# A change to a kernel

A Trainium2 kernel in raw Bass. Each change is traced through the code before it is run; then its result is given, and at the end why.

## The inputs

From the reference program:

~~~python
kernel_name = 'mk_macaron_d1_jaxref_r8_6e2d94'
~~~

The reference program's inputs, by name, type and shape:

~~~text
L0_attn_x: float32 [1, 2048, 128]
L0_attn_norm1_w: float32 [128]
L0_attn_norm1_b: float32 [128]
L0_attn_norm2_w: float32 [128]
L0_attn_norm2_b: float32 [128]
L0_attn_wq: float32 [128, 128]
L0_attn_wk: float32 [128, 128]
L0_attn_wv: float32 [128, 128]
L0_attn_wo: float32 [128, 128]
L0_attn_w1: float32 [512, 128]
L0_attn_b1: float32 [512]
L0_attn_w2: float32 [128, 512]
L0_attn_b2: float32 [128]
L0_attn_ls1: float32 [128]
L0_attn_ls2: float32 [128]
L0_ffn_Wr: float32 [128, 8]
L0_ffn_Wu: float32 [7, 128, 512]
L0_ffn_Wg: float32 [7, 128, 512]
L0_ffn_Wd: float32 [7, 512, 128]
L0_ffn_Wu_s: float32 [128, 512]
L0_ffn_Wg_s: float32 [128, 512]
L0_ffn_Wd_s: float32 [512, 128]
~~~

## The kernel

This version passes the check below. Parts that the changes do not touch are left out, as marked.

~~~python
import numpy as np
import concourse.bass as bass
from concourse import mybir
from contextlib import ExitStack
fp32 = mybir.dt.float32
bf16 = mybir.dt.bfloat16
u32 = mybir.dt.uint32
i32 = mybir.dt.int32
ALU = mybir.AluOpType
ACT = mybir.ActivationFunctionType
AX = mybir.AxisListType
P = 128
# ... lines 13 to 15 left out
CH = 4
# ... lines 17 to 19 left out
NE = 8
# ... lines 21 to 24 left out
HEADS = 16
HD = D // HEADS
WINDOW = 125
NEG = -1e30
class Chain:
    def __init__(self, eng, sem):
        self.eng, self.sem, self.n = eng, sem, 0
    def mark(self, ins):
        self.n += 1
        ins.then_inc(self.sem, 1)
        return self.n
    def link(self, ins):
        self.eng.wait_ge(self.sem, self.mark(ins))
class Consts:
    IDENT = 0
    BEFORE = IDENT + P
    IOTA8 = BEFORE + P
    KTILE = IOTA8 + NE
    ITILE = KTILE + NT
    HALF = ITILE + NS * (NX - 1)
    WIDTH = HALF + NT
def const_tables():
    c = np.zeros((P, Consts.WIDTH), np.float32)
    r = np.arange(P)
    c[:, Consts.IDENT:Consts.IDENT + P] = np.eye(P)
    c[:, Consts.BEFORE:Consts.BEFORE + P] = r[:, None] < r[None, :]
    c[:, Consts.IOTA8:Consts.IOTA8 + NE] = np.arange(NE) - NE
    c[:, Consts.KTILE:Consts.KTILE + NT] = np.arange(NT) * P
    c[:, Consts.ITILE:Consts.HALF] = np.repeat(np.arange(NS), NX - 1)
    c[:, Consts.HALF:] = -0.5
    inv = (1.0 / np.float32(10000.0) ** (np.arange(0, HD, 2, dtype=np.float32) / HD)).astype(np.float32)
    ang = np.outer(np.arange(SEQ, dtype=np.float32), inv).astype(np.float32)
    ang = np.concatenate([ang, ang], axis=1)
    sign = np.where(np.arange(HD) < HD // 2, -1.0, 1.0)
    cos = np.repeat(np.cos(ang).T, HEADS, axis=0).astype(np.float32)
    sin = np.repeat((np.sin(ang) * sign).T, HEADS, axis=0).astype(np.float32)
# ... lines 61 to 67 stand in the diff
        def sem(name):
            return ctx.enter_context(nc.semaphore(f"{tag}_shared_{name}"))
        self.W, self.hT, self.x_sb, self.pU, self.pG, self.pY, self.sg = W, hT, x_sb, pU, pG, pY, sg
        self.lo, self.n, self.steps = lo, hi - lo, (hi - lo) * HC
        self.bufs = min(2, hi - lo)
        self.aT = ctx.enter_context(nc.sbuf_tensor(f"{tag}_shared_aT", [P, self.bufs * HC, 512], fp32))
        self.up_done = sem("up_done")
        self.silu_done = sem("silu_done")
        self.a_ready = sem("a_ready")
        self.down_done = sem("down_done")
        self.added = sem("added")
    def rows(self, c):
        return slice(512 * (self.lo + c), 512 * (self.lo + c) + 512)
    def pe_up(self, pe, k):
        c, j = divmod(k, HC)
        if k >= 2:
            pe.wait_ge(self.a_ready, k - 1)
        pe.matmul(self.pG[k % 2], self.W.Wgs[:, P * j:P * j + P], self.hT[:, self.rows(c)], start=True, stop=True)
        pe.matmul(self.pU[k % 2], self.W.Wus[:, P * j:P * j + P], self.hT[:, self.rows(c)], start=True,
                  stop=True).then_inc(self.up_done, 1)
    def pe_down(self, pe, c):
        pe.wait_ge(self.a_ready, HC * c + HC)
        if c >= 1:
            pe.wait_ge(self.added, c)
        b = HC * (c % self.bufs)
        for t in range(CH):
            for j in range(HC):
                last = pe.matmul(self.pY[:, P * t:P * t + P], self.aT[:, b + j, P * t:P * t + P], self.W.Wds[:, j, :],
# ... lines 96 to 109 left out
    def dve_add(self, dve, c):
        dve.wait_ge(self.down_done, c + 1)
        x = self.x_sb[:, CH * (self.lo + c):CH * (self.lo + c) + CH, :]
        dve.scalar_tensor_tensor(x, self.pY.rearrange("p (t d) -> p t d", d=D), 0.5, x, ALU.mult, ALU.add
                                 ).then_inc(self.added, 1)
# ... lines 115 to 122 left out
def moe(nc, C, W, x_sb, z, tag, x_in, x_out):
# ... lines 124 to 126 left out
    with ctx:
        def sb(name, shape, dt=fp32):
            return ctx.enter_context(nc.sbuf_tensor(f"{tag}_{name}", shape, dt))
        def sem(name):
            return ctx.enter_context(nc.semaphore(f"{tag}_{name}"))
# ... lines 132 to 150 left out
        base = sb("base", [P, NE])
# ... lines 152 to 287 left out
        def _(dve):
# ... lines 289 to 293 left out
            def statistics(g):
# ... lines 295 to 298 left out
                ch.link(last)
                for t in range(CH * g, CH * g + CH):
                    last = dve.bn_aggr(mv[:, t, :], stats[:, t, :])
                ch.link(last)
                dve.tensor_scalar(mv[:, CH * g:CH * g + CH, 1], mv[:, CH * g:CH * g + CH, 1], EPS, None,
                                  ALU.add).then_inc(s_vareps, 1)
            def normalize(g):
                dve.wait_ge(s_rstd, g - NORM_FROM + 1)
                for t in range(CH * g, CH * g + CH):
                    dve.tensor_scalar(h[:, t, :], x_sb[:, t, :], mv[:, t, 0:1], rstd[:, t:t + 1],
                                      ALU.subtract, ALU.mult).then_inc(s_h, 1)
# ... lines 310 to 316 left out
            ch.link(dve.tensor_reduce(top[:, :], plog, AX.X, ALU.max))
            dve.tensor_tensor(lg[:, :, :], plog, top[:, :].unsqueeze(2).to_broadcast([P, NT, NE]),
                              ALU.subtract).then_inc(s_ex_in, 1)
            dve.wait_ge(s_ex_in, 1)
            ch.link(dve.tensor_scalar(cnt[:, :, :].rearrange("p e t -> p (e t)"),
                                      lg[:, :, :].rearrange("p t e -> p (t e)"), 0.0, -float(NE),
                                      ALU.is_ge, ALU.mult))
            cand = cnt[:, :, :].rearrange("p e t -> p (e t)").rearrange("p (t e) -> p t e", e=NE)
            iota = C.c[:, Consts.IOTA8:Consts.IOTA8 + NE].unsqueeze(1).to_broadcast([P, NT, NE])
            ch.link(dve.tensor_tensor(cand, cand, iota, ALU.add))
            ch.link(dve.tensor_reduce(top[:, :], cand, AX.X, ALU.min))
            ch.link(dve.tensor_scalar(top[:, :], top[:, :], float(NE), None, ALU.add))
            dve.tensor_tensor(onehot[:, 0:NT, :], iota, top[:, :].unsqueeze(2).to_broadcast([P, NT, NE]),
                              ALU.is_equal).then_inc(s_oh, 1)
            dve.wait_ge(s_ex, 1)
            ch.link(dve.tensor_reduce(prob[:, :], ex[:, :, :], AX.X, ALU.add))
            ch.link(dve.reciprocal(prob[:, :], prob[:, :]))
# ... lines 334 to 337 left out
            ch.link(dve.tensor_copy(tiles[:, :], ranks[:, NT, :]))
            ch.link(dve.tensor_tensor(cnt[:, :, :], tiles[:, :].unsqueeze(2).to_broadcast([P, NE, NT]),
                                      C.c[:, Consts.KTILE:Consts.KTILE + NT].unsqueeze(1).to_broadcast([P, NE, NT]),
                                      ALU.is_gt))
            ch.link(dve.tensor_reduce(tiles[:, :], cnt[:, :, :], AX.X, ALU.add))
            ch.link(dve.tensor_tensor_scan(ends[:, :], ones8[:, :], tiles[:, :], 0.0, ALU.mult, ALU.add))
            ch.link(dve.tensor_tensor(base[:, :], ends[:, :], tiles[:, :], ALU.subtract))
            ch.link(dve.tensor_scalar(base[:, :], base[:, :], float(P), None, ALU.mult))
            ch.link(dve.memset(base[:, NX:NE], float(PAST)))
            ch.link(dve.tensor_tensor(ex[:, :, :], ranks[:, 0:NT, :],
                                      base[:, :].unsqueeze(1).to_broadcast([P, NT, NE]), ALU.add))
            ch.link(dve.tensor_tensor(ex[:, :, :], ex[:, :, :], onehot[:, 0:NT, :], ALU.mult))
            ch.link(dve.tensor_reduce(slot[:, :], ex[:, :, :], AX.X, ALU.add))
            dve.tensor_copy(put_at[:, :], slot[:, :]).then_inc(s_put_at, 1)
            ch.link(dve.tensor_scalar(get_at[:, :], slot[:, :], float(PAST), None, ALU.min))
            ch.link(dve.tensor_tensor(past[:, :, :],
                                      C.c[0:1, Consts.ITILE:Consts.HALF].rearrange("p (i e) -> p i e", e=NX - 1),
                                      ends[0:1, 0:NX - 1].unsqueeze(1).to_broadcast([1, NS, NX - 1]), ALU.is_ge))
            ch.link(dve.tensor_reduce(eidf[:, :], past[:, :, :], AX.X, ALU.add))
# ... lines 357 to 372 left out
            def combine(g):
                dve.wait_ge(gathered[g], 16 * CH)
                dve.wait_ge(shared.added, g + 1)
                for t in range(CH * g, CH * g + CH):
                    dve.scalar_tensor_tensor(x_sb[:, t, :], z[:, t, :], prob[:, t:t + 1], x_sb[:, t, :],
                                             ALU.mult, ALU.add).then_inc(combined, 1)
# ... lines 379 to 391 left out
        def _(pe):
            ident = C.c[:, Consts.IDENT:Consts.IDENT + P]
            if first:
                pe.wait_ge(C.s_const, 16)
                pe.wait_ge(C.s_bits, 3)
# ... lines 397 to 431 left out
            def rank():
# ... lines 433 to 435 left out
                for s in range(NT):
                    last = pe.matmul(R[:, NE * (s + 1):].rearrange("p (t e) -> p t e", e=NE), C.ones[:, :],
                                     onehot[:, s, :].unsqueeze(1).to_broadcast([P, NT - s, NE]),
# ... lines 439 to 485 left out
            pe.wait_ge(shared.added, FRONT)
# ... lines 487 to 496 left out
                expert_aT(i)
                if i >= 1:
                    expert_down(i - 1)
            expert_down(NS - 1)
            for k in range(FRONT_STEPS, shared.steps):
                shared.pe_up(pe, k)
                if k % HC == 1:
                    pe.wait_ge(e_y, NS)
                    shared.pe_down(pe, k // HC - 1)
            pe.wait_ge(e_y, NS)
            shared.pe_down(pe, shared.n - 1)
def layer_norm(dve, ch, src, stats, mv, dst, s_var, s_rstd, rstd, lo, hi, nth, s_done=None):
    for t in range(lo, hi):
        last = dve.bn_stats(stats[:, t, :], src[:, t, :])
    ch.link(last)
    for t in range(lo, hi):
        last = dve.bn_aggr(mv[:, t, :], stats[:, t, :])
    ch.link(last)
    dve.tensor_scalar(mv[:, lo:hi, 1], mv[:, lo:hi, 1], EPS, None, ALU.add).then_inc(s_var, 1)
    dve.wait_ge(s_rstd, nth + 1)
    for t in range(lo, hi):
        last = dve.tensor_scalar(dst[:, t, :], src[:, t, :], mv[:, t, 0:1], rstd[:, t:t + 1],
                                 ALU.subtract, ALU.mult)
        if s_done is not None:
            last.then_inc(s_done, 1)
    if s_done is None:
        ch.link(last)
SH = 2
# ... lines 525 to 537 stand in the diff
def attention_timeline():
    ev = []
# ... lines 540 to 553 stand in the diff
            c = t // CH
            for s in range(2):
                ev.append((done + NORM2_AT[s], 3, ("norm", c, 3 + s)))
            ev.append((done + NORM2_AT[2], 3, ("turn2", c)))
    for c in range(NCH):
        base = SPT * CH * (c - 1)
        for s in range(3):
            ev.append((base + (NORM_AT[s] if c else s - 3), 3, ("norm", c, s)))
# ... lines 562 to 574 stand in the diff
    ctx = ExitStack()
    with ctx:
        def sb(name, shape, dt=fp32):
            return ctx.enter_context(nc.sbuf_tensor(f"att_{name}", shape, dt))
        def sem(name):
            return ctx.enter_context(nc.semaphore(f"att_{name}"))
        pS = [ctx.enter_context(nc.psum_tensor(f"att_scores{k}", [P, SH, 2 * P], fp32)) for k in range(3)]
        pT = [ctx.enter_context(nc.psum_tensor(f"att_turned{k}", [P, SH, 2, P], fp32)) for k in range(3)]
        pO = ctx.enter_context(nc.psum_tensor("att_out", [P, 512], fp32))
        pM = ctx.enter_context(nc.psum_tensor("att_jobs", [P, 512], fp32))
        def flat_bank(p):
            return p[:, :, :].rearrange("p i k -> p (i k)") if len(p.shape) == 3 else \
                p[:, :, :, :].rearrange("p i s k -> p (i s k)")
        sg = sb("shared_sg", [P, 2, HID])
        shared = SharedExpert(nc, ctx, "att", W, C.hT, x_sb, BACK, NCH, [flat_bank(pS[0]), flat_bank(pS[1])],
                              [flat_bank(pT[0]), flat_bank(pT[1])], flat_bank(pS[2]), sg)
        proj_bank = {("proj", 0, 1): flat_bank(pT[2]), ("proj", 0, 2): pO[:, :]}
        stats = sb("stats", [P, NT, 6])
        mv = sb("mv", [P, NT, 2])
        rstd = sb("rstd", [P, NT])
        h, hT = C.h, C.hT
        part = sb("rope", [P, 2, 2, 512])
        rot = sb("rotary", [P, 2, 2, 512])
        split = [sb(f"split{k}", [P, 3, 512], bf16) for k in range(2)]
        qs = sb("q_stack", [P, 2, HEADS, 512], bf16)
        ks = sb("k_stack", [P, HEADS, 2, 512], bf16)
        va = sb("v_ones", [P, 3, HEADS, 2 * HD])
        mx = sb("mx", [P, 4, HEADS])
        mrest = sb("mx_rest", [P, HEADS])
        mparts = sb("mx_parts", [P, 2, 3 * HEADS], bf16)
        mrows = sb("mx_rows", [3 * HEADS, 2, P], bf16)
        pt = shared.aT[:, :, :].rearrange("p a (h s q) -> p a h s q", h=SH, s=2)
        oT = sg[:, 0, :].rearrange("p (s q) -> p s q", q=P)
        junk = sg[:, 1, :].bitcast(bf16).rearrange("p (n k) -> p n k", n=4)
        den = sb("den", [P, HEADS])
        o = sb("o", [P, D])
        oo = sb("oo", [P, D])
        s_v = sem("dve_chain")
        s_p = sem("pool_chain")
        s_var = sem("var_ready")
        s_rstd = sem("rstd_ready")
        s_h = sem("h_ready")
        s_hT = sem("hT_ready")
        s_fill = [sem(f"stack_rows_filled{k}") for k in range(2)]
        s_va = sem("v_ones_set")
        s_comb = sem("combined")
        s_full = sem("job_bank_full")
        s_free = sem("job_bank_free")
        s_rope = sem("rope_terms_ready")
        s_split = [sem(f"{k}_parts_ready") for k in "qk"]
        s_rot = [sem(f"rotary_loaded{k}") for k in range(2)]
        s_stack = [sem(f"{k}_stacked") for k in "qk"]
        s_S = sem("scores_done")
        s_max = sem("max_ready")
        s_ms = sem("max_parts_ready")
# ... lines 630 to 635 stand in the diff
        in_pM = ("max_turn", "v", "out", "turn", "proj", "turn2")
        job = {e: n for n, e in enumerate(e for e in timeline if e[0] in in_pM)}
        splits = {e: n for n, e in enumerate(e for e in timeline if e[0] == "split")}
# ... lines 639 to 655 stand in the diff
                    does[e[0]](*e[1:])
        block = ctx.enter_context(nc.Block())
        @block.sync
        def _(sp):
            def load_rotary(c):
                for k, name in enumerate(("cos_table", "sin_table")):
                    sp.dma_start(rot[:, c % 2, k, :], A[name][:, 512 * c:512 * c + 512]).then_inc(s_rot[c % 2], 16)
            stack_fill = A["stack_fill"].bitcast(bf16)
            def fill(k):
                zero = stack_fill[0:1, :].rearrange("a (h n) -> a h n", n=512)
                ones = stack_fill[1:2, :].rearrange("a (h n) -> a h n", n=512)
                rest = P - MROW - 3
                sp.dma_start(qs[MROW:P, k, :, :], zero.to_broadcast([P - MROW, HEADS, 512])).then_inc(s_fill[k], 16)
                sp.dma_start(ks[MROW:MROW + 3, :, k, :], ones.to_broadcast([3, HEADS, 512])).then_inc(s_fill[k], 16)
                sp.dma_start(ks[MROW + 3:P, :, k, :], zero.to_broadcast([rest, HEADS, 512])).then_inc(s_fill[k], 16)
            def stack(c, which):
                sp.wait_ge(s_split[which], c + 1)
                if c >= 2 and which == 0:
                    sp.wait_ge(s_T, SPT * CH * (c - 1))
                    zero = stack_fill[0:1, :].rearrange("a (h n) -> a h n", n=512)
                    sp.dma_start(qs[MROW:MROW + 3, c % 2, :, :], zero.to_broadcast([3, HEADS, 512])
                                 ).then_inc(s_fill[c % 2], 16)
                if c >= 2 and which == 1:
                    sp.wait_ge(s_T, SPT * (CH * (c - 1) + 1))
                to = qs[:, c % 2, :, :] if which == 0 else ks[:, :, c % 2, :]
                for m, k in enumerate((Q_PARTS, K_PARTS)[which]):
                    sp.dma_start(to[HD * m:HD * m + HD, :, :], split[which][:, k, :]).then_inc(s_stack[which], 16)
                if which == (c > 0) and c + 2 < NCH:
                    load_rotary(c + 2)
            def max_rows(t):
                c, j = divmod(t, CH)
                sp.wait_ge(s_free, job[("max_turn", t)] + 1)
                for k in range(3):
                    sp.dma_start(qs[MROW + k:MROW + k + 1, c % 2, :, P * j:P * j + P],
                                 mrows[HEADS * k:HEADS * k + HEADS, t % 2, :]).then_inc(s_mr[t % 2], 16)
            load_rotary(0)
            load_rotary(1)
            fill(0)
            fill(1)
            walk(timeline, {"stack": stack, "max_rows": max_rows})
        @block.gpsimd
        def _(pool):
            ch = Chain(pool, s_p)
            norms = [0]
            def norm(c, s):
                if s in (2, 4):
                    return
                norms[0] += 1
# ... lines 704 to 712 stand in the diff
                ch.link(pool.tensor_copy(p1, m))
                ch.link(pool.tensor_tensor(mrest[:, :], m, p1, ALU.subtract))
                ch.link(pool.tensor_copy(p2, mrest[:, :]))
                pool.tensor_tensor(p3, mrest[:, :], p2, ALU.subtract).then_inc(s_ms, 1)
            gather_results(pool, C, z, C.gathered["m1"], 1)
            norm(0, 0)
            norm(0, 1)
# ... lines 720 to 726 stand in the diff
                act.wait_ge(s_full, job[("turn", c)] + 1)
                act.activation(hT[:, 512 * c:512 * c + 512], pM[:, :], ACT.Identity,
                               scale=W.n1w[:, 0:1], bias=W.n1b[:, 0:1]).then_inc(s_free, 1)
            def v(t):
                act.wait_ge(s_full, job[("v", t)] + 1)
                if t >= 3:
                    act.wait_ge(s_PV, SPT * (t - 1))
                act.activation(va[:, t % 3, :, 0:HD], pM[:, 0:P].rearrange("p (h d) -> p h d", d=HD),
                               ACT.Copy).then_inc(s_free, 1)
            def max_turn(t):
                act.wait_ge(s_full, job[("max_turn", t)] + 1)
                if t >= 2:
                    act.wait_ge(s_mr[t % 2], 48 * (t // 2))
                act.activation(mrows[:, t % 2, :], pM[:, 0:P // 2].bitcast(bf16)[0:3 * HEADS, :], ACT.Copy
                               ).then_inc(s_free, 1)
            def out(t, s):
                if s == 0:
                    act.wait_ge(s_PV, SPT * (t + 1))
                    if t >= 1:
                        act.wait_ge(s_full, job[("out", t - 1, 0)] + 1)
                    act.activation(oT[:, :, :], pO[:, :].rearrange("p (s q) -> p s q", q=P), ACT.Copy
                                   ).then_inc(s_oe, 1)
                if s == 1:
                    act.wait_ge(s_full, job[("out", t, 1)] + 1)
                    act.activation(oo[:, :], pM[:, 0:P], ACT.Copy).then_inc(s_free, 1)
            def turned(k):
                act.wait_ge(s_T, k + 1)
                if k >= 4:
                    act.wait_ge(s_PV, k - 3)
                if k < SPT:
                    src, dst = pT[k % 3][:, :, 1, :], pt[:, k % 4, :, 1, :]
                else:
                    src, dst = pT[k % 3][:, :, :, :], pt[:, k % 4, :, :, :]
                act.activation(dst, src, ACT.Exp).then_inc(s_exp, 1)
# ... lines 761 to 766 left out
            walk(early, {"turn": turn})
            act.wait_ge(s_va, 1)
            walk(main, {"turn": turn, "v": v, "max_turn": max_turn, "out": out, "turned": turned,
                        "turn2": turn2})
        @block.vector
        def _(dve):
            ch = Chain(dve, s_v)
            norms = [0]
            def norm(c, s):
                lo, hi = CH * c, CH * c + CH
                if s == 0:
                    dve.wait_ge(C.gathered["m1"][c], 16 * CH)
                    if c >= BACK:
                        dve.wait_ge(shared.added, c - BACK + 1)
                    for t in range(lo, hi):
                        dve.scalar_tensor_tensor(x_sb[:, t, :], z[:, t, :], C.prob[:, t:t + 1], x_sb[:, t, :],
                                                 ALU.mult, ALU.add).then_inc(s_comb, 1)
                    dve.wait_ge(s_comb, hi)
                if s in (1, 2, 4):
                    dve.wait_ge(s_rstd, norms[0])
                    for t in range(lo, hi):
                        src, dst = (x_sb[:, t, :], z[:, t, :]) if s == 1 else (z[:, t, :], h[:, t, :])
                        last = dve.tensor_scalar(dst, src, mv[:, t, 0:1], rstd[:, t:t + 1],
                                                 ALU.subtract, ALU.mult)
# ... lines 791 to 793 left out
                    ch.link(last)
# ... lines 795 to 799 left out
                ch.link(last)
                for t in range(lo, hi):
                    last = dve.bn_aggr(mv[:, t, :], stats[:, t, :])
                ch.link(last)
                dve.tensor_scalar(mv[:, lo:hi, 1], mv[:, lo:hi, 1], EPS, None, ALU.add).then_inc(s_var, 1)
                norms[0] += 1
            def proj(c, s):
                dve.wait_ge(s_full, job[("proj", c, s)] + 1)
                dve.wait_ge(s_rot[c % 2], 32 * (c // 2 + 1))
                if c >= 1:
                    dve.wait_ge(s_split[s // 2], c)
                src = proj_bank.get(("proj", c, s), pM[:, :])
                dve.scalar_tensor_tensor(part[:, s // 2, s % 2, :], src, HD ** -0.5 if s < 2 else 1.0,
                                         rot[:, c % 2, s % 2, :], ALU.mult, ALU.mult).then_inc(s_rope, 1)
                dve.wait_ge(s_rope, 4 * c + s + 1)
                dve.sem_inc(s_free, 1)
            def out(t, s):
                if s == 0:
                    dve.wait_ge(s_full, job[("out", t, 0)] + 1)
                    rows = pM[:, :].rearrange("p (h w) -> p h w", w=32)
                    ch.link(dve.reciprocal(den[:, :].unsqueeze(2), rows[:, :, HD:HD + 1]))
                    if t >= 1:
                        dve.wait_ge(s_full, job[("out", t - 1, 1)] + 1)
                    dve.tensor_tensor(o[:, :].rearrange("p (h d) -> p h d", d=HD), rows[:, :, 0:HD],
                                      den[:, :].unsqueeze(2).to_broadcast([P, HEADS, HD]), ALU.mult
                                      ).then_inc(s_free, 1)
                if s == 2:
                    dve.wait_ge(s_full, job[("out", t, 2)] + 1)
                    dve.tensor_tensor(z[:, t, :], pM[:, 0:P], z[:, t, :], ALU.add).then_inc(s_free, 1)
            def scores(k):
                t = k // SPT
                dve.wait_ge(s_S, k + 1)
                for i in range(SH):
                    n = SH * k + i
                    head = n % HEADS
                    if n >= 4:
                        dve.wait_ge(s_max, n - 3)
                    if t >= 4 and head == 0:
                        dve.wait_ge(s_ms, t - 3)
                    keys = slice(0, 2 * P) if t else slice(P, 2 * P)
# ... lines 840 to 848 stand in the diff
            ch.link(dve.tensor_tensor(W.woT[:, :], W.woT[:, :], W.ls1[:, :], ALU.mult))
            shared.dve_mult(dve, 0)
            shared.dve_mult(dve, 1)
            norm(0, 0)
            shared.dve_mult(dve, 2)
            norm(0, 1)
# ... lines 855 to 861 stand in the diff
            dve.memset(pO[:, :], 0.0).then_inc(s_va, 1)
            walk(main, does)
        @block.tensor
        def _(pe):
            ident = C.c[:, Consts.IDENT:Consts.IDENT + P]
            nth_norm = {}
            for e in timeline:
                if e[0] == "norm" and e[2] in (2, 4):
                    nth_norm[e[1], e[2]] = len(nth_norm) + 1
            def start(e):
                if e in proj_bank:
                    return
                if e == ("proj", 0, 3):
                    pe.wait_ge(s_free, job[("proj", 0, 0)] + 1)
                elif job[e] >= 1:
                    pe.wait_ge(s_free, job[e])
            def turn(c):
                start(("turn", c))
                pe.wait_ge(s_h, nth_norm[c, 2])
                for j in range(CH):
                    last = pe.transpose(pM[:, P * j:P * j + P], h[:, CH * c + j, :], ident)
                last.then_inc(s_full, 1)
            def turn2(c):
                start(("turn2", c))
                pe.wait_ge(s_h, nth_norm[c, 4])
                for j in range(CH):
                    last = pe.transpose(pM[:, P * j:P * j + P], h[:, CH * c + j, :], ident)
                last.then_inc(s_full, 1)
# ... lines 890 to 897 left out
            def max_turn(t):
                start(("max_turn", t))
                pe.wait_ge(s_ms, t + 1)
                pe.transpose(pM[:, 0:P // 2].bitcast(bf16)[0:3 * HEADS, :], mparts[:, t % 2, :], C.identb[:, :]
# ... lines 902 to 914 left out
                return slice(P * (t % (2 * CH)), P * (t % (2 * CH)) + P)
            def scores(k):
                t = k // SPT
                c, j = divmod(t, CH)
                if k % (SPT * CH) == 0:
                    for which in range(2):
                        pe.wait_ge(s_stack[which], STACKED * (c + 1))
                    pe.wait_ge(s_fill[c % 2], 16 * (3 + (c >= 2)))
                if k >= 3:
                    pe.wait_ge(s_max, SH * (k - 2))
                for i in range(SH):
                    head = (SH * k + i) % HEADS
                    q = qs[:, c % 2, head, P * j:P * j + P]
                    keys = ks[:, head, :, :].rearrange("p c n -> p (c n)")
                    dst = pS[k % 3][:, i, :]
                    if t % (2 * CH):
                        last = pe.matmul(dst, q, keys[:, key_tile(t - 1).start:key_tile(t).stop], start=True, stop=True)
                    else:
                        if t:
                            pe.matmul(dst[:, 0:P], q, keys[:, key_tile(t - 1)], start=True, stop=True)
                        last = pe.matmul(dst[:, P:], q, keys[:, key_tile(t)], start=True, stop=True)
                last.then_inc(s_S, 1)
            def turned(k):
                t = k // SPT
                c, j = divmod(t, CH)
                if k % SPT == 0:
                    pe.wait_ge(s_mr[t % 2], 48 * (t // 2 + 1))
                if k >= 3:
# ... lines 943 to 958 stand in the diff
                if k == 0:
                    pe.wait_ge(s_free, job[("v", 0)] + 1)
# ... lines 961 to 967 stand in the diff
                    dst = pO[32 * g:32 * g + 2 * HD, P * s:P * s + P]
                    if t:
                        pe.matmul(dst, va[:, (t - 1) % 3, head, :], pt[:, k % 4, i, 0, :], start=True, stop=False)
                    last = pe.matmul(dst, va[:, t % 3, head, :], pt[:, k % 4, i, 1, :], start=t == 0, stop=True)
                last.then_inc(s_PV, 1)
            does = {"turn": turn, "proj": proj, "v": v, "max_turn": max_turn, "out": out,
                    "scores": scores, "turned": turned, "values": values, "turn2": turn2}
            for k in range(HC):
                shared.pe_up(pe, k)
            pe.wait_ge(C.s_w2, 16 * C.N_W2)
            projected = early.index(("proj", 0, 3)) + 1
            walk(early[:projected], does)
            shared.pe_down(pe, 0)
            walk(early[projected:], does)
            pe.wait_ge(shared.added, 1)
            walk(main, does)
def ffn(nc, C, W, x_sb, z):
    ctx = ExitStack()
    with ctx:
        def sb(name, shape, dt=fp32):
            return ctx.enter_context(nc.sbuf_tensor(f"ffn_{name}", shape, dt))
        def sem(name):
            return ctx.enter_context(nc.semaphore(f"ffn_{name}"))
        bank = [ctx.enter_context(nc.psum_tensor(f"ffn_bank{k}", [P, 512], fp32)) for k in range(8)]
        pT, pF, pY = bank[0:2], bank[2:6], bank[6:8]
        stats = sb("stats", [P, NT, 6])
        mv = sb("mv", [P, NT, 2])
        rstd = sb("rstd", [P, NT])
# ... lines 996 to 1009 left out
        s_add = sem("added")
# ... lines 1011 to 1014 left out
        def _(pool):
# ... lines 1016 to 1021 left out
            def residual(g):
                xg = x_sb[:, CH * g:CH * g + CH, :]
                ch.link(pool.tensor_tensor(xg, xg, z[:, CH * g:CH * g + CH, :], ALU.add))
                pool.tensor_tensor(xg, xg, W.b2[:, :].unsqueeze(1).to_broadcast([P, CH, D]), ALU.add).then_inc(s_xz, 1)
            pow(0)
            ch.link(pool.tensor_tensor(W.b2[:, :], W.b2[:, :], W.ls2[:, :], ALU.mult))
# ... lines 1028 to 1035 left out
        def _(dve):
            ch = Chain(dve, s_v)
            def norm(n, src):
                layer_norm(dve, ch, src, stats, mv, h, s_var, s_rstd, rstd, CH * norms[n], CH * norms[n] + CH, n, s_h)
            norm(0, z)
            dve.tensor_tensor(W.w2T[:, :, :], W.w2T[:, :, :], W.ls2[:, :].unsqueeze(1).to_broadcast([P, HC, D]),
                              ALU.mult).then_inc(s_w, 1)
            for g in range(NCH):
# ... lines 1044 to 1046 left out
                dve.tensor_tensor(xg, pY[g % 2][:, :].rearrange("p (t d) -> p t d", d=D), xg, ALU.add).then_inc(s_add, 1)
                if g < NCH - 1:
                    dve.wait_ge(s_add, g + 1)
                    norm(g + 1, x_sb)
# ... lines 1051 to 1116 left out
def program(nc, A, out, upto="x3"):
    ctx = ExitStack()
    with ctx:
        def sb(name, shape, dt=fp32):
            return ctx.enter_context(nc.sbuf_tensor(name, shape, dt))
        def sem(name):
            return ctx.enter_context(nc.semaphore(name))
        C, W = Shared(), Shared()
        C.hs_dram = nc.dram_tensor("sorted_rows", [PAST + SEQ, D], fp32).ap()
        C.ys_dram = nc.dram_tensor("sorted_results", [PAST + P, D], fp32).ap()
        C.c = sb("consts", [P, Consts.WIDTH])
        C.before = sb("before", [P, P], bf16)
        C.ones = sb("ones", [P, P], bf16)
        C.s_const = sem("consts_loaded")
        C.s_w = [sem(f"{k}_weights_loaded") for k in ("router", "shared", "expert")]
        C.s_zero = sem("zeros_written")
        C.s_zeroed = sem("scratch_zeroed")
        C.s_bits = sem("bf16_consts_ready")
        x_sb = sb("x_rows", [P, NT, D])
        C.h = sb("h_rows", [P, NT, D])
        C.gathered = {tag: [sem(f"{tag}_gathered{g}") for g in range(NCH)] for tag in ("m1", "m2")}
        C.hT = sb("moe_hT", [P, SEQ])
        C.prob = sb("prob", [P, NT])
        C.get_at = sb("get_at", [P, NT], u32)
# ... lines 1141 to 1147 left out
        def load_consts(eng):
            eng.dma_start(C.c[:, :], A["const_table"]).then_inc(C.s_const, 16)
            eng.dma_start(C.masks32[:, :], A["mask_table"]).then_inc(C.s_mask, 16)
        def load_moe_weights(eng):
            for kind, dst, src in (
# ... lines 1153 to 1157 left out
                (2, W.Wu[:, :].rearrange("p (e n) -> p e n", e=NX), A["L0_ffn_Wu"].rearrange("e p n -> p e n")),
                (2, W.Wd[:, :].rearrange("p (e c d) -> p e c d", e=NX, c=HC),
                 A["L0_ffn_Wd"].rearrange("e (c p) d -> p e c d", p=P)),
            ):
                eng.dma_start(dst, src).then_inc(C.s_w[kind], 16)
            eng.wait_ge(C.s_zero, 1)
            for dst, n in ((C.hs_dram[0:PAST, :], NS), (C.ys_dram[PAST:PAST + P, :], 1)):
                eng.dma_start(dst.rearrange("(t p) d -> p t d", p=P),
                              C.zeros[:, 0:1, :].to_broadcast([P, n, D])).then_inc(C.s_zeroed, 16)
        def load_block_weights(eng):
            def row(name):
                return A[name].rearrange("(a n) -> a n", a=1).to_broadcast([P, D])
            def column(name):
                return A[name].rearrange("(p a) -> p a", a=1)
            for dst, src in (
                (W.wqT[:, :], A["wqT"]), (W.wqrT[:, :], A["wqrT"]), (W.wkT[:, :], A["wkT"]),
                (W.wkrT[:, :], A["wkrT"]), (W.wvT[:, :], A["wvT"]), (W.woT[:, :], A["woT"]),
                (W.w1T[:, :], A["w1T"]), (W.w2T[:, :, :], A["w2T"].rearrange("(c p) d -> p c d", p=P)),
                (W.b1[:, :], A["b1_columns"]),
                (W.b2[:, :], row("L0_attn_b2")), (W.ls1[:, :], row("L0_attn_ls1")), (W.ls2[:, :], row("L0_attn_ls2")),
                (W.n1w[:, :], column("L0_attn_norm1_w")), (W.n1b[:, :], column("L0_attn_norm1_b")),
                (W.n2w[:, :], column("L0_attn_norm2_w")), (W.n2b[:, :], column("L0_attn_norm2_b")),
            ):
                eng.dma_start(dst, src).then_inc(C.s_w2, 16)
        def make_consts(nc, dve):
            dve.memset(C.zeros[:, :, :], 0.0).then_inc(C.s_zero, 1)
            dve.wait_ge(C.s_const, 16)
            dve.tensor_copy(C.before[:, :], C.c[:, Consts.BEFORE:Consts.BEFORE + P]).then_inc(C.s_bits, 1)
# ... lines 1186 to 1197 stand in the diff
        W.w1T = sb("w1T_sb", [D, HID])
        W.w2T = sb("w2T_sb", [P, HC, D])
        W.b1 = sb("b1_sb", [P, HC])
        W.b2, W.ls1, W.ls2 = (sb(n + "_rows", [P, D]) for n in ("b2", "ls1", "ls2"))
        W.n1w, W.n1b, W.n2w, W.n2b = (sb(n + "_col", [D, 1]) for n in ("n1w", "n1b", "n2w", "n2b"))
        C.N_W2 = 16
        z = sb("z_rows", [P, NT, D])
        C.load_consts, C.load_moe_weights, C.load_block_weights, C.make_consts = (
            load_consts, load_moe_weights, load_block_weights, make_consts)
        x_in = A["L0_attn_x"].rearrange("b s d -> (b s) d")
        x_out = out.rearrange("b s d -> (b s) d")
        moe(nc, C, W, x_sb, z, "m1", x_in, None)
        attention(nc, A, C, W, x_sb, z)
        ffn(nc, C, W, x_sb, z)
        if upto == "x2":
            store(nc, x_sb, x_out)
            return
        moe(nc, C, W, x_sb, z, "m2", None, x_out)
_INS = ["L0_attn_x", "L0_attn_norm1_w", "L0_attn_norm1_b", "L0_attn_norm2_w", "L0_attn_norm2_b",
        "L0_attn_b2", "L0_attn_ls1", "L0_attn_ls2",
        "L0_ffn_Wr", "L0_ffn_Wu", "L0_ffn_Wg", "L0_ffn_Wd", "L0_ffn_Wu_s", "L0_ffn_Wg_s", "L0_ffn_Wd_s"]
def inputs_for_launch(inputs):
    a = {n: np.ascontiguousarray(inputs[n]) for n in _INS}
    turned = np.concatenate([np.arange(HD // 2, HD), np.arange(HD // 2)])
    plain = (np.arange(HEADS)[None, :] * HD + np.arange(HD)[:, None]).reshape(-1)
    rows = (np.arange(HEADS)[None, :] * HD + turned[:, None]).reshape(-1)
    wq, wk = np.asarray(inputs["L0_attn_wq"]), np.asarray(inputs["L0_attn_wk"])
    for n, w in (("wqT", wq[plain]), ("wqrT", wq[rows]), ("wkT", wk[plain]), ("wkrT", wk[rows]),
                 ("wvT", np.asarray(inputs["L0_attn_wv"])), ("woT", np.asarray(inputs["L0_attn_wo"])),
                 ("w1T", np.asarray(inputs["L0_attn_w1"])), ("w2T", np.asarray(inputs["L0_attn_w2"]))):
        a[n] = np.ascontiguousarray(w.T)
    a["b1_columns"] = np.ascontiguousarray(np.asarray(inputs["L0_attn_b1"]).reshape(HC, P).T)
    a["stack_fill"] = np.repeat(np.array([[0x0000], [0xBF80]], np.uint16), HEADS * 512, axis=1)
# ... lines 1231 to 1243 left out
~~~

## The check

Each version is built for the chip and then run in the instruction-level simulator with its race detector on. The run must end, and the outputs must be finite and agree with the reference within bounds. A version can fail by a data race, a semaphore race, a deadlock, NaN or inf, wrong values, a read of memory that it has not written, or a refusal by the build. The simulator fills memory that was never written with NaN and refuses most reads of bytes that still belong to an earlier tile.

## Change 1, to the kernel above

~~~diff
--- before.py
+++ after.py
@@ -61,7 +61,7 @@
     q, k = np.arange(P)[:, None], np.arange(2 * P)[None, :] - P
     ok = (q - k >= 0) & (q - k < WINDOW)
     mask = np.where(ok, 0.0, NEG).astype(np.float32)
-    masks = np.concatenate([mask, mask[:, :P].T, mask[:, P:].T], axis=1)
+    masks = np.concatenate([mask, mask[:, :P].T], axis=1)
     return c, cos, sin, masks
 class SharedExpert:
     def __init__(self, nc, ctx, tag, W, hT, x_sb, lo, hi, pU, pG, pY, sg):
@@ -525,13 +525,14 @@
 SPT = HEADS // SH
 NK = NT * SPT
 LAG = 16
+VALUES_AFTER = 3
 MAX_AT, V_AT = 10.5, 16.0
 OUT_AT = (-1, 2, 3)
 NORM2_AT = (5.0, 7.0, 9.5)
 NORM_AT = (-14, -10, -7)
 TURN_AT = (0, 0.2, 2.5, 2.5)
 PROJ_AT = ((6, 7, 14, 15), (1.5, 2.5, 7, 8), (6, 7, 14, 15), (6, 7, 14, 15))
-SPLIT_AFTER = 2.2
+SPLIT_AT = ((16.2, 24.2, 0), (4.2, 14.2, 2), (9.2, 17.2, 2), (9.2, 17.2, 2))
 MROW = HD * 6
 Q_PARTS = (0, 0, 1, 1, 0, 2)
 K_PARTS = (0, 1, 0, 1, 2, 0)
@@ -540,14 +541,15 @@
     for k in range(NK):
         ev.append((k, 0, ("scores", k)))
         ev.append((k + LAG, 1, ("turned", k)))
-        ev.append((k + LAG + 2, 2, ("values", k)))
+        ev.append((k + LAG + 1.5, 2, ("select", k)))
+        ev.append((k + LAG + VALUES_AFTER, 2, ("values", k)))
     for t in range(NT):
         k = SPT * t
         ev.append((k + 9, 0, ("max_split", t)))
         ev.append((k + MAX_AT, 3, ("max_turn", t)))
         ev.append((k + MAX_AT + 0.2, 3, ("max_rows", t)))
         ev.append((k + V_AT, 3, ("v", t)))
-        done = k + LAG + 2 + SPT
+        done = k + LAG + VALUES_AFTER + SPT
         for s in range(3):
             ev.append((done + OUT_AT[s], 3, ("out", t, s)))
         if t % CH == CH - 1 and t < NT - 1:
@@ -562,13 +564,13 @@
         ev.append((base + TURN_AT[c], 3, ("turn", c)))
         for s, at in enumerate(PROJ_AT[c]):
             ev.append((base + at, 3, ("proj", c, s)))
-            if s % 2:
-                free = base + LAG + 1 + SPT * (s // 2) if c else 0
-                ev.append((base + at + SPLIT_AFTER, 3, ("split", c, s // 2)))
-                if c:
-                    ev.append((max(base + at + SPLIT_AFTER + 7, free), 3, ("stack", c, s // 2)))
-                else:
-                    ev.append((base + 27 - 0.1 * s, 3, ("stack", c, s // 2)))
+        for which in range(2):
+            at, pace = SPLIT_AT[c][which], SPLIT_AT[c][2]
+            for i in range(5):
+                ev.append((base + at + pace * i, 3, ("split", c, which, i)))
+            ready = base + at + 5 * pace + 1
+            free = base + LAG + 1 + SPT * which
+            ev.append((max(ready, free) if c else base + 27 - 0.1 * which, 3, ("stack", c, which)))
     ev.sort(key=lambda e: e[:2])
     return [e[2] for e in ev]
 def attention(nc, A, C, W, x_sb, z):
@@ -630,6 +632,7 @@
         s_mr = [sem(f"max_rows_ready{k}") for k in range(2)]
         s_T = sem("turned_done")
         s_exp = sem("exp_done")
+        s_sel = sem("own_tile_masked")
         s_PV = sem("values_done")
         s_oe = sem("out_copied")
         timeline = attention_timeline()
@@ -639,17 +642,22 @@
         first = timeline.index(("scores", 0))
         early, main = timeline[:first], timeline[first:]
         STACKED = 16 * len(Q_PARTS)
-        def split_parts(eng, ch, c, which):
-            eng.wait_ge(s_rope, 4 * c + 2 * which + 2)
-            if c >= 1:
-                eng.wait_ge(s_stack[which], STACKED * c)
+        def split_part(eng, ch, c, which, i):
             a, b = part[:, which, 0, :], part[:, which, 1, :]
             p1, p2, p3 = (split[which][:, k, :] for k in range(3))
-            eng.tensor_tensor(p1, a, b, ALU.add)
-            ch.link(eng.tensor_tensor(a, a, b, ALU.add))
-            eng.tensor_tensor(p2, a, p1, ALU.subtract)
-            ch.link(eng.tensor_tensor(b, a, p1, ALU.subtract))
-            eng.tensor_tensor(p3, b, p2, ALU.subtract).then_inc(s_split[which], 1)
+            if i == 0:
+                eng.wait_ge(s_rope, 4 * c + 2 * which + 2)
+                if c >= 1:
+                    eng.wait_ge(s_stack[which], STACKED * c)
+                eng.tensor_tensor(p1, a, b, ALU.add)
+            if i == 1:
+                ch.link(eng.tensor_tensor(a, a, b, ALU.add))
+            if i == 2:
+                eng.tensor_tensor(p2, a, p1, ALU.subtract)
+            if i == 3:
+                ch.link(eng.tensor_tensor(b, a, p1, ALU.subtract))
+            if i == 4:
+                eng.tensor_tensor(p3, b, p2, ALU.subtract).then_inc(s_split[which], 1)
         def walk(events, does):
             for e in events:
                 if e[0] in does:
@@ -704,9 +712,14 @@
                 pool.wait_ge(s_var, norms[0])
                 pool.tensor_tensor(rstd[:, CH * c:CH * c + CH], mv[:, CH * c:CH * c + CH, 1],
                                    C.c[:, Consts.HALF:Consts.HALF + CH], ALU.pow).then_inc(s_rstd, 1)
-            def do_split(c, which):
+            def do_split(c, which, i):
                 if (c, which) != (0, 1):
-                    split_parts(pool, ch, c, which)
+                    split_part(pool, ch, c, which, i)
+            def select(k):
+                pool.wait_ge(s_exp, k + 1)
+                own = pt[:, k % 4, :, 1, :]
+                pool.affine_select(out=own, in_=own, pattern=[[0, SH], [1, P]], compare_op=ALU.is_ge, fill=0.0,
+                                   base=0, channel_multiplier=-1).then_inc(s_sel, 1)
             def max_split(t):
                 pool.wait_ge(s_max, HEADS * (t + 1))
                 m, (p1, p2, p3) = mx[:, t % 4, :], (mparts[:, t % 2, HEADS * k:HEADS * k + HEADS] for k in range(3))
@@ -720,7 +733,7 @@
             gather_results(pool, C, z, C.gathered["m1"], 2)
             gather_results(pool, C, z, C.gathered["m1"], 3)
             walk(early[early.index(("norm", 0, 1)) + 1:], {"norm": norm, "split": do_split})
-            walk(main, {"norm": norm, "split": do_split, "max_split": max_split})
+            walk(main, {"norm": norm, "split": do_split, "max_split": max_split, "select": select})
         @block.scalar
         def _(act):
             def turn(c):
@@ -840,9 +853,9 @@
                     dve.tensor_tensor_reduce(junk[:, n % 4, keys], pS[k % 3][:, i, keys],
                                              C.masks32[:, keys], 1.0, -3e38, ALU.add, ALU.max,
                                              mx[:, t % 4, head:head + 1]).then_inc(s_max, 1)
-            def do_split(c, which):
+            def do_split(c, which, i):
                 if (c, which) == (0, 1):
-                    split_parts(dve, ch, c, which)
+                    split_part(dve, ch, c, which, i)
             does = {"norm": norm, "proj": proj, "out": out, "scores": scores, "split": do_split}
             ch.link(dve.memset(va[:, :, :, :], 1.0))
             dve.wait_ge(C.s_w2, 16 * C.N_W2)
@@ -855,7 +868,7 @@
             shared.dve_mult(dve, 3)
             norm(0, 2)
             rest = early[early.index(("norm", 0, 2)) + 1:]
-            added = rest.index(("split", 0, 1)) + 1
+            added = rest.index(("split", 0, 1, 4)) + 1
             walk(rest[:added], does)
             shared.dve_add(dve, 0)
             walk(rest[added:], does)
@@ -943,16 +956,15 @@
                     pe.wait_ge(s_exp, k - 2)
                 sides = (0, 1) if t else (1,)
                 dst = pT[k % 3]
-                mask = C.masksT[:, :].rearrange("p (s q) -> p s q", q=P)[:, sides[0]:, :]
-                pe.matmul(dst[:, :, sides[0]:, :], C.identb[:, :],
-                          mask.unsqueeze(1).to_broadcast([P, SH, len(sides), P]), start=True, stop=False)
+                if t:
+                    pe.matmul(dst[:, :, 0, :], C.identb[:, :], C.masksT[:, :].unsqueeze(1).to_broadcast([P, SH, P]),
+                              start=True, stop=False)
                 for i in range(SH):
                     head = (SH * k + i) % HEADS
                     keys = ks[:, head, :, :].rearrange("p c n -> p (c n)")
                     for s in sides:
                         last = pe.matmul(dst[:, i, s, :], keys[:, key_tile(t - 1 + s)],
-                                         qs[:, c % 2, head, P * j:P * j + P], start=False,
-                                         stop=i == SH - 1 and s == 1)
+                                         qs[:, c % 2, head, P * j:P * j + P], start=s == 1, stop=True)
                 last.then_inc(s_T, 1)
             def values(k):
                 t = k // SPT
@@ -961,7 +973,7 @@
                 if k % SPT == 0 and t >= 1:
                     pe.wait_ge(s_free, job[("v", t)] + 1)
                     pe.wait_ge(s_oe, t)
-                pe.wait_ge(s_exp, k + 1)
+                pe.wait_ge(s_sel, k + 1)
                 for i in range(SH):
                     head = (SH * k + i) % HEADS
                     s, g = divmod(head, 4)
@@ -1186,12 +1198,12 @@
             dve.memset(C.ones[:, :], 1.0).then_inc(C.s_bits, 1)
             dve.tensor_copy(C.identb[:, :], C.c[:, Consts.IDENT:Consts.IDENT + P])
             dve.wait_ge(C.s_mask, 16)
-            dve.tensor_copy(C.masksT[:, :], C.masks32[:, 2 * P:4 * P]).then_inc(C.s_bits, 1)
+            dve.tensor_copy(C.masksT[:, :], C.masks32[:, 2 * P:3 * P]).then_inc(C.s_bits, 1)
         C.zeros = sb("zeros", [P, 1, D])
         C.s_mask = sem("masks_loaded")
         C.s_w2 = sem("block_weights_loaded")
-        C.masks32 = sb("masks32", [P, 4 * P])
-        C.masksT = sb("masksT", [P, 2 * P], bf16)
+        C.masks32 = sb("masks32", [P, 3 * P])
+        C.masksT = sb("masksT", [P, P], bf16)
         C.identb = sb("identb", [P, P], bf16)
         W.wqT, W.wqrT, W.wkT, W.wkrT, W.wvT, W.woT = (
             sb(n + "_sb", [D, D]) for n in ("wqT", "wqrT", "wkT", "wkrT", "wvT", "woT"))
~~~

### Trace

**Step 1, inventory.**
- `const_tables`: `masks` loses its third block (own tile, transposed) and becomes [128, 384].
- Constants and `attention_timeline`: `VALUES_AFTER = 3`, and `SPLIT_AT` replaces `SPLIT_AFTER`. New ("select", k) events stand at k+17.5, and values move from k+18 to k+19. Splits become five events per (c, which), and the stack times change.
- New semaphore `s_sel`.
- `split_parts` becomes `split_part` with index i. Buffers `part` and `split`; semaphores `s_rope`, `s_stack`, `s_split`.
- Pool: `select(k)` runs `affine_select` in place on `pt[:, k % 4, :, 1, :]`.
- DVE: `do_split` takes i, and `added` looks for ("split", 0, 1, 4).
- PE `turned`: the mask matmul covers only side 0 and only for t ≥ 1; key matmuls use `start=s == 1, stop=True`. Bank `pT[k % 3]`.
- PE `values`: waits on `s_sel` instead of `s_exp`.
- `masks32` is [P, 384], `masksT` is [P, 128].

**Step 2, mask tables.** `masks32[:, 2 * P:3 * P]` is columns 256..383, which hold `mask[:, :P].T`, the previous-tile mask. The DVE score pass reads only `masks32[:, keys]` with keys inside 0..255. Widths match at 384 and 128. The host declaration of "mask_table" is left out.

**Step 3, split order.** Does pace 0 scramble the five parts of chunk 0? `ev.sort(key=lambda e: e[:2])` is stable, so i = 0..4 keep their append order. For c=0, base is -32: split(0,0) is at -15.8, after proj(0,1) at -25; split(0,1) is at -7.8, after proj(0,3) at -17. All are early. For c=1, which 0: parts at 4.2, 6.2, 8.2, 10.2, 12.2, and proj(1,1) at 2.5 comes before. The stack is at max(15.2, 17) = 17. Which 1: last part 22.2, stack 25.2, before scores(32). For c=2 the stacks fall at 52.2 and 60.2, before scores(64).

Interleaved Pool work cannot alter `part` or `split`. Parts 1 and 3 still pass through `ch.link`, so parts 2 and 4 read settled a, p1, b and p2. Each elementwise part also stays in its Q7 core's own partitions. proj(2,0) at 38 waits `s_split[0]` for 2, which part 4 of chunk 1 supplies at 12.2.

**Step 4, deadlock through `s_sel`?** ACT `turned(k)` at k+16 waits `s_PV >= k-3`, meaning values(k-4) at k+15. select(k) at k+17.5 waits `s_exp >= k+1`. values(k) at k+19 waits `s_sel >= k+1`. Every edge points backward in the timeline.
- k=0: exp 16, select 17.5, values 19.
- k=4: exp at 20 needs values(0) at 19.
- out(t,0) is at 8t+26 with priority 3, after values(8t+7) at 8t+26 with priority 2.
- values(8t) at 8t+19 needs out(t-1,0) at 8t+18 and v(t) at 8t+16.

Pool's other waits (among them `s_max` at 8t+9 and `s_var`) are also earlier. On the DVE, split(0,1) now follows norm(1,0) at -14 and norm(1,1) at -10. These need only the gather, and `rstd` from Pool, whose preceding split(0,0) needs proj(0,1). No cycle appears.

**Step 5, races on pt.** The wait dropped in `values` covered both sides of `pt`. Select waits `s_exp >= k+1` before incrementing, so `s_sel` carries that order to PE, including side 0. ACT reuses slot k%4 only after `s_PV`, which follows select. That ordering is complete.

**Step 6, what select keeps.** The pattern is `[[0, SH], [1, P]]` with multiplier -1, so the index is q - partition. In `pt` the partition is the key and the free index is the query. The operand is SBUF, which Pool can reach. Kept: q ≥ key. The removed table also required `q - k < WINDOW`, with `WINDOW = 125`. Inside one tile q - key reaches 127. Pairs (125,0), (126,0), (127,0), (126,1), (127,1), (127,2) were masked and now stay. That is six extra weights per head per tile. For t=0 nothing else masks them. Rows 125..127 therefore get wrong softmax sums, a modest but real change. Future keys may have larger exponentials, but select overwrites them with 0.0.

**Step 7, written bits in `turned`.** `pT[k % 3]` is [128, 2, 2, 128] fp32: 512 columns, exactly one 2 KiB bank. For t ≥ 1 the PE issues:
1. mask, `start=True`, columns of (0,0) and (1,0): bank bits cleared, then set there.
2. i=0, s=0, `start=False`: adds the scores onto the mask.
3. i=0, s=1, `start=True`: writes (0,1).
4. i=1, s=0, `start=False`.
5. i=1, s=1, `start=True`.

Does matmul 3 disturb (1,0)? The Trainium skill's PSUM page says a first-matmul flag clears the bits of the whole bank over the quadrants written, not only its own columns. All 128 output partitions are written, so the bits of (1,0) go clear. Matmul 4 then overwrites the mask rather than adding to it.

Example t=1, k=8: head 0 keeps its previous-tile mask; head 1 loses it. The same holds for every odd head, at t=1, at a middle tile, and at the last. Region (0,0) already holds its finished sum, since clearing touches bits only.

**Step 8, consequence.** For odd heads, all 128 previous-tile keys receive exp(score - max), where max came from the masked DVE pass. The correct set is key > q+3, so up to all 128 extra keys enter. No later step masks side 0: select touches only side index 1. The ones columns of `va` also sum them into the denominator. The result stays finite for ordinary normalized scores, but it is a different attention. The old code used one start over the entire bank and then only `start=False`, which preserved the bits.

**Step 9, remaining places.** For t=0, only side 1 is written and read (`k < SPT` in ACT), each with `start=True`, so nothing unwritten is read. `values` groups still finish in consecutive pairs before another start in their quadrant.

**Step 10, weighing.** The bank-wide bit clear is certain on every schedule and alters half the heads for every tile after the first. The lost window edge is a second, smaller value error. No ordering, space or operand fault was found. The forecast is finite but wrong outputs; the main doubt is whether the layer scale `ls1` shrinks the difference below the bounds.

Verdict before the run: it gives wrong values (chance of passing: 11 in 100).

### Result

The version produced NaN or inf.

~~~text
NonfiniteError: dt.float32@att_turned0_set+128:[[512, 128], [256, 2], [1, 128]]_acted has 1 nonfinite elements, 0.0030517578125%
~~~

## Trying a fix

`att_turned0` is `pT[0]`; offset 128 with `[256, 2], [1, 128]` is side 1 of both heads, read by the `k < SPT` branch of ACT `turned`. One of 128 * 2 * 128 = 32768 elements is 0.00305%. The change dropped this side's mask, while DVE's row maximum still leaves future keys out. A future score more than about 88 above that maximum overflows fp32 `Exp`, before `select` can write 0.0. The fault needs a bound ahead of `Exp`; Pool cannot access PSUM, so DVE caps side 1 at 1.0, above permitted scores, and `select` remains the mask. Steps 6 and 7 name two further slips, mended too: the lost `WINDOW` edge gets a second select, and own-tile starts move before the previous-tile mask.

~~~diff
--- before.py
+++ after.py
@@ -634,4 +634,5 @@
         s_exp = sem("exp_done")
         s_sel = sem("own_tile_masked")
+        s_cap = sem("own_tile_capped")
         s_PV = sem("values_done")
         s_oe = sem("out_copied")
@@ -719,6 +720,9 @@
                 pool.wait_ge(s_exp, k + 1)
                 own = pt[:, k % 4, :, 1, :]
-                pool.affine_select(out=own, in_=own, pattern=[[0, SH], [1, P]], compare_op=ALU.is_ge, fill=0.0,
-                                   base=0, channel_multiplier=-1).then_inc(s_sel, 1)
+                ch.link(pool.affine_select(out=own, in_=own, pattern=[[0, SH], [1, P]], compare_op=ALU.is_ge,
+                                           fill=0.0, base=0, channel_multiplier=-1))
+                late = pt[:, k % 4, :, 1, WINDOW:P]
+                pool.affine_select(out=late, in_=late, pattern=[[0, SH], [-1, P - WINDOW]], compare_op=ALU.is_ge,
+                                   fill=0.0, base=-1, channel_multiplier=1).then_inc(s_sel, 1)
             def max_split(t):
                 pool.wait_ge(s_max, HEADS * (t + 1))
@@ -765,4 +769,5 @@
             def turned(k):
                 act.wait_ge(s_T, k + 1)
+                act.wait_ge(s_cap, k + 1)
                 if k >= 4:
                     act.wait_ge(s_PV, k - 3)
@@ -857,5 +862,10 @@
                 if (c, which) == (0, 1):
                     split_part(dve, ch, c, which, i)
-            does = {"norm": norm, "proj": proj, "out": out, "scores": scores, "split": do_split}
+            def turned(k):
+                dve.wait_ge(s_T, k + 1)
+                own = pT[k % 3][:, :, 1, :]
+                dve.tensor_scalar(own, own, 1.0, None, ALU.min).then_inc(s_cap, 1)
+            does = {"norm": norm, "proj": proj, "out": out, "scores": scores, "split": do_split,
+                    "turned": turned}
             ch.link(dve.memset(va[:, :, :, :], 1.0))
             dve.wait_ge(C.s_w2, 16 * C.N_W2)
@@ -955,15 +965,16 @@
                 if k >= 3:
                     pe.wait_ge(s_exp, k - 2)
-                sides = (0, 1) if t else (1,)
+                sides = (1, 0) if t else (1,)
                 dst = pT[k % 3]
-                if t:
-                    pe.matmul(dst[:, :, 0, :], C.identb[:, :], C.masksT[:, :].unsqueeze(1).to_broadcast([P, SH, P]),
-                              start=True, stop=False)
-                for i in range(SH):
-                    head = (SH * k + i) % HEADS
-                    keys = ks[:, head, :, :].rearrange("p c n -> p (c n)")
-                    for s in sides:
+                for s in sides:
+                    if s == 0:
+                        pe.matmul(dst[:, :, 0, :], C.identb[:, :],
+                                  C.masksT[:, :].unsqueeze(1).to_broadcast([P, SH, P]), start=True, stop=False)
+                    for i in range(SH):
+                        head = (SH * k + i) % HEADS
+                        keys = ks[:, head, :, :].rearrange("p c n -> p (c n)")
                         last = pe.matmul(dst[:, i, s, :], keys[:, key_tile(t - 1 + s)],
-                                         qs[:, c % 2, head, P * j:P * j + P], start=s == 1, stop=True)
+                                         qs[:, c % 2, head, P * j:P * j + P], start=s == 1,
+                                         stop=s == 1 or i == SH - 1)
                 last.then_inc(s_T, 1)
             def values(k):
~~~

Every own-tile input to `Exp` is now at most 1.0, and both mask edges are zeroed before `values`. The previous-tile sums no longer lose their bits to a later start. DVE handles the same `turned` event between PE and ACT, so each new wait points to that event or an earlier one. The risks are the negative pattern in the second select, one more semaphore, and an ordering that the race detector rejects; passing looks more likely than failing. Chance of passing: 79 in 100.

The patched version passed the check.

The pass confirms that the capped operand of `Exp` no longer breaks the check, with finite outputs within bounds. It does not prove the second select or the new matmul order, neither tested alone, and the patched version was not run on a chip. This is a cure. It gives up the direct step from PE to ACT: DVE gains a pass over PSUM at each k. ACT's remaining wait on `s_T` is more than needed, since `s_cap` implies it.

## Why change 1 failed

Two facts decide the case. The check counts a non-finite value on the way, not only in an output. And subtracting a maximum bounds an exponent only for the elements that the maximum covers: here DVE adds `C.masks32[:, keys]` before it reduces. Before the change the identity matmul put `NEG` under both kinds of excluded own-tile score, future keys and the window edge, so `Exp` gave 0 there. The message does not tell which kind overflowed.

On a chip (not run), a future key's infinity would likely be replaced before `values` gets past its wait on `s_sel`, so this report alone is likely the checker's objection; the bank-clear fault would harm a chip.

The trace in hindsight. Step 6 went wrong: "Future keys may have larger exponentials, but select overwrites them with 0.0." It looked at the final value and never asked whether the exponential itself is finite. Step 8 repeated the assumption with "The result stays finite for ordinary normalized scores"; no bound was worked out. The printed code sets none: early query rows have few allowed keys, and ACT runs before Pool. Step 10 inherited this and ranked value errors first, although t = 0 is exponentiated before any t ≥ 1.

The bank clear of step 7 stands by the Trainium skill's PSUM page and the code, but the first run stopped earlier and did not show it. The patched version lacks it: both own-tile starts come first, then the mask's start, then only `start=False`. It also lacks step 6's six window-edge pairs, which its second select sets to 0.0.

To carry over. When a mask moves from before an exponential to after it, check whether the subtracted maximum still covers every element exponentiated; if it covers only allowed keys, the intermediate can overflow even though a later select overwrites it.
